# A change to a kernel

A Trainium2 kernel in raw Bass. Each change is traced through the code before it is run; then its result is given, and at the end why.

## The inputs

From the reference program:

~~~python
kernel_name = 'mk_conv_seq_d2_conv_nchw192_r2_f984e7'
~~~

The reference program's inputs, by name, type and shape:

~~~text
x: float32 [32, 96, 56, 56]
L0_conv_wg1: float32 [32, 96]
L0_conv_bn2_g: float32 [32]
L0_conv_bn2_b: float32 [32]
L0_conv_bn2_m: float32 [32]
L0_conv_bn2_v: float32 [32]
L0_conv_wg2: float32 [32, 32]
L0_conv_bg2: float32 [32]
L0_conv_beta: float32 [1]
L0_conv_w1d: float32 [96, 96, 3]
L0_conv_b1d: float32 [96]
L0_conv_bn1_g: float32 [96]
L0_conv_bn1_b: float32 [96]
L0_conv_bn1_m: float32 [96]
L0_conv_bn1_v: float32 [96]
L1_conv_w1: float32 [24, 96]
L1_conv_gamma: float32 [24]
L1_conv_beta: float32 [24]
L1_conv_running_mean: float32 [24]
L1_conv_running_var: float32 [24]
L1_conv_w2: float32 [864, 24]
L1_conv_b2: float32 [864]
L1_conv_bias: float32 [96]
~~~

## The kernel

This version passes the check below.

~~~python
from contextlib import ExitStack
import concourse.bass as bass
from concourse import mybir
NIMG, C, H, W = 32, 96, 56, 56
HW = H * W
P = 128
QUAD = 32
PER = C // QUAD
GROUP = P // QUAD
NGROUP = NIMG // GROUP
TILES = NGROUP * PER
DCT = 7
BLK = H // DCT
CELLS = DCT * DCT
NF = 32
RED = 24
HID = 32
TAPS = 4
LEFT_UP, UP, RIGHT_UP, LEFT = 0, 1, 2, 3
EPS = 1e-05
ROUND = 12582912.0
PAD = W
BANK = 512
IN_BUFS = 9
OUT_BUFS = 4
VECTOR_ROWS, MIXED_ROWS, ARRAY_ROWS = 27, 15, 14
TOP_B = VECTOR_ROWS
TOP_A = VECTOR_ROWS + MIXED_ROWS
CHUNK_A = (ARRAY_ROWS + 1) // 2
CHUNK_B = (MIXED_ROWS + 1) // 2
BANK_A, BANK_B, BANK_D, BANK_S = 0, 2, 4, 7
AHEAD = 5
QUARTER = HW // 4
GATE_HALF = QUARTER // 2
HEAD_FOLDED = (0, 4, 3)
HEAD_PART = 5
ONCE = (4, 5)
E_GATE1 = 0
E_GATE2 = E_GATE1 + NF
E_CHAN = E_GATE2 + NF
E_GATE = E_CHAN + 5
E_HID = E_GATE + 6
E_END = E_HID + 4
N_ONES = 0
N_SHIFT = N_ONES + NF
N_TRI = N_SHIFT + 2 * NF
N_EDGE = N_TRI + NF
N_CHAN = N_EDGE + 2
N_BASIS = N_CHAN + C
N_TAP = N_BASIS + CELLS
N_END = N_TAP + TAPS * C
W_BIAS = 0
W_MIX = W_BIAS + PER
W_HIDE = W_MIX + PER * C
W_IDENT = W_HIDE + HID
W_IMAGE = W_IDENT + P
W_PICK = W_IMAGE + GROUP
W_SPREAD = W_PICK + (2 * PER - 1) * QUAD
W_END = W_SPREAD + PER * P
S_MIXED = 0
S_TOTAL = S_MIXED + GROUP
S_HIDDEN = S_TOTAL + GROUP
S_TAPS = S_HIDDEN + GROUP
S_SPREAD = S_TAPS + TAPS * GROUP
S_MASK = S_SPREAD + PER * TAPS * GROUP
S_FILT = S_MASK + GROUP
S_GATE2 = S_FILT + PER * CELLS
S_SUM = S_GATE2 + 1
S_BOUNDS = S_SUM + 1
S_LATER = S_BOUNDS + 2
S_ABOVE = S_LATER + C
S_END = S_ABOVE + C
def build(nc, x, early, narrow, wide, out):
    fp32 = mybir.dt.float32
    ALU = mybir.AluOpType
    ACT = mybir.ActivationFunctionType
    AX = mybir.AxisListType
    x_tiles = x.rearrange("n c h w -> (n c) (h w)").rearrange("(g p t) f -> g t p f", p=P, t=PER)
    out_tiles = out.rearrange("n c h w -> (n c) (h w)").rearrange("(g p t) f -> g t p f", p=P, t=PER)
    x_image0 = x[0, :, :, :].rearrange("c h w -> c (h w)").rearrange("(q t) (j f) -> t j q f", t=PER, j=GROUP)
    with ExitStack() as ctx:
        def sb(name, shape):
            return ctx.enter_context(nc.sbuf_tensor(name, shape, fp32))
        def sem(name):
            return ctx.enter_context(nc.semaphore(name))
        xin = sb("xin", [P, IN_BUFS, PAD + HW])
        xout = sb("xout", [P, OUT_BUFS, HW])
        halves = sb("halves", [P, 2, DCT, BLK * W // 2])
        gate_one = sb("gate_one", [QUAD, PER, E_END])
        gate_w = sb("gate_w", [P, PER, P])
        gate_in = sb("gate_in", [P, E_HID - E_GATE2])
        early_sb = sb("early_sb", [C, E_END - E_GATE2])
        narrow_sb = sb("narrow_sb", [NF, N_END])
        wide_sb = sb("wide_sb", [P, W_END])
        zeros = sb("zeros", [P, BANK])
        stats = sb("stats", [P, 2, PER, CELLS])
        sums = sb("sums", [P, 2 * PER])
        by_image = sb("by_image", [P, 2, PER, GROUP])
        lift = sb("lift", [C, GROUP])
        total = sb("total", [C, GROUP])
        hidden = sb("hidden", [HID, GROUP])
        taps = sb("taps", [C, TAPS, GROUP])
        spread = sb("spread", [P, PER * TAPS, GROUP])
        coef = sb("coef", [P, 2, PER, TAPS])
        diag = sb("diag", [P, 2, TAPS, P])
        edges = sb("edges", [P, 3, TOP_A])
        expo = sb("expo", [P, 1])
        rs_chan = sb("rs_chan", [C, 1])
        rs_gate = sb("rs_gate", [P, 1])
        rs_hid = sb("rs_hid", [HID, 1])
        a_chan = sb("a_chan", [C, 1])
        b_chan = sb("b_chan", [C, 1])
        a_gate = sb("a_gate", [P, 1])
        b_gate = sb("b_gate", [P, 1])
        a_hid = sb("a_hid", [HID, 1])
        b_hid = sb("b_hid", [HID, 1])
        gate_sum = sb("gate_sum", [P, 1])
        gate_act = sb("gate_act", [NF, 1])
        xg = sb("xg", [NF, 1])
        inv_s = sb("inv_s", [NF, 1])
        share = sb("share", [NF, 1])
        count = sb("count", [NF, 1])
        bounds = sb("bounds", [NF, 2])
        hit = sb("hit", [NF, C])
        chosen = sb("chosen", [NF, PER, QUAD])
        chosen_rows = sb("chosen_rows", [NF, PER, GROUP, QUAD])
        w_gate2 = gate_in[:, 0:NF]
        gate_par = gate_in[:, E_GATE - E_GATE2:E_HID - E_GATE2]
        chan_par = early_sb[:, E_CHAN - E_GATE2:E_GATE - E_GATE2]
        hid_par = early_sb[0:HID, E_HID - E_GATE2:E_END - E_GATE2]
        ones = narrow_sb[:, N_ONES:N_SHIFT]
        shift = narrow_sb[:, N_SHIFT:N_TRI].rearrange("p (a b) -> p a b", a=2)
        tri = narrow_sb[:, N_TRI:N_EDGE]
        edge = narrow_sb[:, N_EDGE:N_CHAN]
        chan = narrow_sb[:, N_CHAN:N_BASIS]
        basis = narrow_sb[:, N_BASIS:N_TAP]
        w_tap = narrow_sb[:, N_TAP:N_END].rearrange("p (k c) -> p k c", k=TAPS)
        bias = wide_sb[:, W_BIAS:W_MIX]
        w_mix = wide_sb[:, W_MIX:W_HIDE].rearrange("p (t c) -> p t c", t=PER)
        w_hid = wide_sb[0:C, W_HIDE:W_IDENT]
        ident = wide_sb[:, W_IDENT:W_IMAGE]
        image_of = wide_sb[:, W_IMAGE:W_PICK]
        pick = [wide_sb[:, W_PICK + (PER - 1 - t) * QUAD:W_PICK + (PER - 1 - t) * QUAD + C] for t in range(PER)]
        to_rows = wide_sb[0:C, W_SPREAD:W_END].rearrange("p (t r) -> p t r", t=PER)
        image0 = xout[:, OUT_BUFS - 1, 0:PER * QUARTER].rearrange("p (t f) -> p t f", t=PER)
        banks = ctx.enter_context(nc.psum_tensor("banks", [P, 8, BANK], fp32))
        acc_a = banks[:, BANK_A:BANK_B, :].rearrange("p b f -> p (b f)")[:, BANK - CHUNK_A * W:BANK + (ARRAY_ROWS - CHUNK_A) * W]
        acc_b = banks[:, BANK_B:BANK_D, :].rearrange("p b f -> p (b f)")[:, BANK - CHUNK_B * W:BANK + (MIXED_ROWS - CHUNK_B) * W]
        acc_d = banks[:, BANK_D:BANK_S, :].rearrange("p b f -> p (b f)")[:, 0:VECTOR_ROWS * W]
        small = banks[:, BANK_S, :]
        p_mixed = small[0:C, S_MIXED:S_TOTAL]
        p_total = small[0:C, S_TOTAL:S_HIDDEN]
        p_hidden = small[0:HID, S_HIDDEN:S_TAPS]
        p_taps = small[0:C, S_TAPS:S_SPREAD].rearrange("p (k n) -> p k n", k=TAPS)
        p_spread = small[:, S_SPREAD:S_MASK].rearrange("p (a n) -> p a n", n=GROUP)
        p_mask = small[:, S_MASK:S_FILT]
        p_filt = small[:, S_FILT:S_GATE2]
        p_gate2 = small[0:NF, S_GATE2:S_SUM]
        p_s = small[0:NF, S_SUM:S_BOUNDS]
        p_bounds = small[0:NF, S_BOUNDS:S_LATER]
        p_later = small[0:NF, S_LATER:S_ABOVE]
        p_above = small[0:NF, S_ABOVE:S_END]
        def grid(k):
            return xin[:, k % IN_BUFS, :].rearrange("p (r c) -> p r c", c=W)
        def result(k):
            return xout[:, k % OUT_BUFS, :].rearrange("p (r c) -> p r c", c=W)
        def above_rows(k, first, end):
            return xin[:, k % IN_BUFS, first * W:end * W]
        def weight(k, which):
            return coef[:, k // PER % 2, k % PER, which:which + 1]
        def window(first, end, which):
            rows = slice(first + 1, end + 1) if which == LEFT else slice(first, end)
            if which == RIGHT_UP:
                return rows, slice(1, W), slice(0, W - 1)
            return rows, slice(0, W - 1), slice(1, W)
        gate_copied = sem("gate_copied")
        gate_one_in = sem("gate_one_in")
        early_in = sem("early_in")
        narrow_in = sem("narrow_in")
        wide_in = sem("wide_in")
        image0_in = [sem(f"image0_in_{t}") for t in range(PER)]
        part_in = sem("part_in")
        loaded = [sem(f"loaded_{b}") for b in range(IN_BUFS)]
        stored = [sem(f"stored_{b}") for b in range(OUT_BUFS)]
        zeroed = sem("zeroed")
        gate_zeroed = sem("gate_zeroed")
        gate_placed = sem("gate_placed")
        pad_zeroed = sem("pad_zeroed")
        expo_set = sem("expo_set")
        rsqrt_done = sem("rsqrt_done")
        fold = sem("fold")
        folded = sem("folded")
        gate_mm = sem("gate_mm")
        gate_relu = sem("gate_relu")
        gate2_mm = sem("gate2_mm")
        gate_tanh = sem("gate_tanh")
        xg_done = sem("xg_done")
        s_mm = sem("s_mm")
        assign = sem("assign")
        counted = sem("counted")
        bounds_mm = sem("bounds_mm")
        hit_done = sem("hit_done")
        later_mm = sem("later_mm")
        chosen_done = sem("chosen_done")
        rows_chosen = sem("rows_chosen")
        filt_mm = sem("filt_mm")
        mask_set = sem("mask_set")
        once_folded = sem("once_folded")
        twice_folded = sem("twice_folded")
        cells_done = sem("cells_done")
        weighed = sem("weighed")
        summed = sem("summed")
        sums_done = sem("sums_done")
        total_mm = sem("total_mm")
        lift_done = sem("lift_done")
        total_done = sem("total_done")
        hidden_mm = sem("hidden_mm")
        hidden_done = sem("hidden_done")
        taps_mm = sem("taps_mm")
        gained_done = sem("gained_done")
        spread_mm = sem("spread_mm")
        spread_done = sem("spread_done")
        coef_done = sem("coef_done")
        diag_done = sem("diag_done")
        seeded_a = sem("seeded_a")
        seeded_b = sem("seeded_b")
        seeded_d = sem("seeded_d")
        conv_a = sem("conv_a")
        conv_b = sem("conv_b")
        a_out = sem("a_out")
        b_out = sem("b_out")
        tap0_done = sem("tap0_done")
        tap2_done = sem("tap2_done")
        d_out = sem("d_out")
        edge_begun = sem("edge_begun")
        edge_out = sem("edge_out")
        block = ctx.enter_context(nc.Block())
        @block.sync
        def _(sp):
            sp.dma_start(early_sb[:, :], early[:, E_GATE2:E_END]).then_inc(early_in, 16)
            sp.dma_start(gate_one[:, :, :], early.rearrange("(q t) e -> q t e", t=PER)).then_inc(gate_one_in, 16)
            for t in range(PER):
                sp.dma_start(image0[:, t, :], x_image0[t]).then_inc(image0_in[t], 16)
            sp.dma_start(narrow_sb[:, :], narrow).then_inc(narrow_in, 16)
            def load(k, first=0, end=H):
                return sp.dma_start(xin[:, k % IN_BUFS, PAD + first * W:PAD + end * W],
                                    x_tiles[k // PER, k % PER][:, first * W:end * W])
            def store(k, first=0, end=H):
                sp.dma_start(out_tiles[k // PER, k % PER][:, first * W:end * W],
                             xout[:, k % OUT_BUFS, first * W:end * W]).then_inc(stored[k % OUT_BUFS], 16)
            load(0).then_inc(loaded[0], 16)
            load(1).then_inc(loaded[1], 16)
            load(2, 0, HEAD_PART * BLK).then_inc(part_in, 16)
            load(2, HEAD_PART * BLK, H).then_inc(loaded[2], 16)
            sp.dma_start(wide_sb[:, :], wide).then_inc(wide_in, 16)
            for k in range(PER, IN_BUFS):
                load(k).then_inc(loaded[k], 16)
            for k in range(TILES - 1):
                sp.wait_ge(b_out, k + 1)
                sp.wait_ge(edge_out, k + 1)
                if k + IN_BUFS < TILES:
                    load(k + IN_BUFS).then_inc(loaded[k % IN_BUFS], 16)
                sp.wait_ge(d_out, k + 1)
                sp.wait_ge(a_out, k + 1)
                store(k)
            k = TILES - 1
            sp.wait_ge(a_out, TILES)
            store(k, TOP_A, H)
            sp.wait_ge(d_out, TILES)
            sp.wait_ge(edge_out, TILES)
            store(k, 0, TOP_B)
            sp.wait_ge(b_out, TILES)
            store(k, TOP_B, TOP_A)
            for b in range(OUT_BUFS):
                parts = 2 if b == k % OUT_BUFS else 0
                sp.wait_ge(stored[b], 16 * (TILES // OUT_BUFS + parts))
        @block.gpsimd
        def _(pool):
            eng = nc.gpsimd
            eng.memset(gate_w[:, :, :], 0.0).then_inc(gate_zeroed, 1)
            eng.memset(expo[:, :], -0.5).then_inc(expo_set, 1)
            pool.wait_ge(expo_set, 1)
            pool.wait_ge(fold, 3)
            eng.tensor_tensor(rs_gate[:, :], b_gate[:, :], expo[:, 0:1], ALU.pow).then_inc(rsqrt_done, 1)
            eng.tensor_tensor(rs_chan[:, :], b_chan[:, :], expo[0:C, :], ALU.pow).then_inc(rsqrt_done, 1)
            eng.tensor_tensor(rs_hid[:, :], b_hid[:, :], expo[0:HID, 0:1], ALU.pow).then_inc(rsqrt_done, 1)
            def fold_once(j, end=DCT):
                cells = xin[:, j % IN_BUFS, PAD:].rearrange("p (a h f) -> p a h f", a=DCT, h=2)[:, 0:end, :, :]
                eng.tensor_tensor(halves[:, j % 2, 0:end, :], cells[:, :, 0, :], cells[:, :, 1, :],
                                  ALU.add).then_inc(once_folded, 1)
            def fold_twice(j):
                cells = halves[:, j % 2, :, :].rearrange("p a (h f) -> p a h f", h=2)
                eng.tensor_tensor(cells[:, :, 0, :], cells[:, :, 0, :], cells[:, :, 1, :],
                                  ALU.add).then_inc(twice_folded, 1)
            pool.wait_ge(loaded[1], 16)
            pool.wait_ge(counted, 1)
            fold_once(1, HEAD_FOLDED[1])
            pool.wait_ge(part_in, 16)
            fold_once(2, HEAD_FOLDED[2])
            for j in ONCE:
                pool.wait_ge(loaded[j], 16)
                pool.wait_ge(cells_done, j - 1 if j == 4 else 2)
                fold_once(j)
            for k in range(TILES):
                pool.wait_ge(coef_done, k // PER + 1)
                pool.wait_ge(pad_zeroed, 1)
                if k >= OUT_BUFS:
                    pool.wait_ge(stored[k % OUT_BUFS], 16 * (k // OUT_BUFS))
                pool.wait_ge(loaded[k % IN_BUFS], 16 * (k // IN_BUFS + 1))
                rows = grid(k)[:, 0:TOP_A, 0:2]
                each = coef[:, k // PER % 2, k % PER, UP:RIGHT_UP + 1].rearrange("p (r c) -> p r c", r=1)
                eng.tensor_tensor(edges[:, 0:2, :].rearrange("p c r -> p r c"), rows, each.broadcast_to([P, TOP_A, 2]),
                                  ALU.mult).then_inc(edge_begun, 1)
                pool.wait_ge(edge_begun, 2 * k + 1)
                eng.tensor_tensor(edges[:, 2, :], edges[:, 0, :], edges[:, 1, :], ALU.add).then_inc(edge_begun, 1)
                pool.wait_ge(edge_begun, 2 * k + 2)
                eng.tensor_tensor(result(k)[:, 0:TOP_A, 0], edges[:, 2, :],
                                  bias[:, k % PER:k % PER + 1].broadcast_to([P, TOP_A]), ALU.add).then_inc(edge_out, 1)
                j = k + AHEAD + 1
                if j < TILES:
                    pool.wait_ge(loaded[j % IN_BUFS], 16 * (j // IN_BUFS + 1))
                    pool.wait_ge(cells_done, j - 1)
                    fold_once(j)
                    pool.wait_ge(once_folded, j - 1)
                    fold_twice(j)
        @block.vector
        def _(dve):
            vec = nc.vector
            vec.memset(zeros[:, :], 0.0).then_inc(zeroed, 1)
            vec.memset(xin[:, :, 0:PAD], 0.0).then_inc(pad_zeroed, 1)
            dve.wait_ge(early_in, 16)
            for j in range(GROUP):
                vec.tensor_copy(gate_in[QUAD * j:QUAD * (j + 1), :], early_sb[0:NF, 0:E_HID - E_GATE2]).then_inc(gate_copied, 1)
            vec.tensor_scalar(b_chan[:, :], chan_par[:, 4:5], EPS, None, ALU.add).then_inc(fold, 1)
            vec.tensor_scalar(b_hid[:, :], hid_par[:, 3:4], EPS, None, ALU.add).then_inc(fold, 1)
            dve.wait_ge(gate_copied, GROUP)
            vec.tensor_scalar(b_gate[:, :], gate_par[:, 3:4], EPS, None, ALU.add).then_inc(fold, 1)
            dve.wait_ge(gate_zeroed, 1)
            dve.wait_ge(gate_one_in, 16)
            for j in range(GROUP):
                vec.tensor_copy(gate_w[QUAD * j:QUAD * (j + 1), :, NF * j:NF * (j + 1)],
                                gate_one[:, :, E_GATE1:E_GATE2]).then_inc(gate_placed, 1)
            dve.wait_ge(rsqrt_done, 1)
            vec.tensor_tensor(a_gate[:, :], gate_par[:, 0:1], rs_gate[:, :], ALU.mult).then_inc(fold, 1)
            dve.wait_ge(fold, 4)
            vec.tensor_tensor(b_gate[:, :], gate_par[:, 2:3], a_gate[:, :], ALU.mult).then_inc(fold, 1)
            dve.wait_ge(fold, 5)
            vec.tensor_tensor(b_gate[:, :], gate_par[:, 1:2], b_gate[:, :], ALU.subtract).then_inc(folded, 1)
            dve.wait_ge(rsqrt_done, 3)
            vec.tensor_tensor(a_chan[:, :], chan_par[:, 2:3], rs_chan[:, :], ALU.mult).then_inc(fold, 1)
            vec.tensor_tensor(b_chan[:, :], chan_par[:, 0:1], chan_par[:, 1:2], ALU.subtract).then_inc(fold, 1)
            vec.tensor_tensor(a_hid[:, :], hid_par[:, 0:1], rs_hid[:, :], ALU.mult).then_inc(fold, 1)
            dve.wait_ge(fold, 8)
            vec.tensor_tensor(b_chan[:, :], b_chan[:, :], a_chan[:, :], ALU.mult).then_inc(fold, 1)
            vec.tensor_tensor(b_hid[:, :], hid_par[:, 2:3], a_hid[:, :], ALU.mult).then_inc(fold, 1)
            dve.wait_ge(fold, 10)
            vec.tensor_tensor(b_chan[:, :], b_chan[:, :], chan_par[:, 3:4], ALU.add).then_inc(folded, 1)
            vec.tensor_tensor(b_hid[:, :], hid_par[:, 1:2], b_hid[:, :], ALU.subtract).then_inc(folded, 1)
            vec.tensor_scalar(a_hid[:, :], a_hid[:, :], 1.0 / HW, None, ALU.mult).then_inc(folded, 1)
            def cells_of(j, first=0, end=DCT):
                return stats[:, 0, j % PER, first * DCT:end * DCT].rearrange("p (a c) -> p a c", c=DCT)
            def sum_direct(j, first=0, end=DCT):
                return vec.tensor_reduce(cells_of(j, first, end),
                                         xin[:, j % IN_BUFS, PAD + first * BLK * W:PAD + end * BLK * W].rearrange(
                                             "p (a b c d) -> p a c b d", b=BLK, c=DCT, d=BLK), AX.XY, ALU.add)
            def sum_once_folded(j, folds, end=DCT):
                dve.wait_ge(once_folded, folds)
                return vec.tensor_reduce(cells_of(j, 0, end), halves[:, j % 2, 0:end, :].rearrange(
                    "p a (b c d) -> p a c b d", c=DCT, d=BLK), AX.XY, ALU.add)
            def sum_twice_folded(j):
                dve.wait_ge(twice_folded, j - AHEAD)
                return vec.tensor_reduce(cells_of(j), halves[:, j % 2, :, 0:BLK * W // 4].rearrange(
                    "p a (b c d) -> p a c b d", c=DCT, d=BLK), AX.XY, ALU.add)
            def sum_ahead(j):
                if j in ONCE:
                    sum_once_folded(j, j - 1).then_inc(cells_done, 1)
                else:
                    sum_twice_folded(j).then_inc(cells_done, 1)
            def of_image(n):
                return p_mask.rearrange("p (a n) -> p a n", a=1).broadcast_to([P, n, GROUP])
            def weigh_cells(g):
                dve.wait_ge(cells_done, PER * (g + 1))
                vec.tensor_tensor(stats[:, 1, :, :].rearrange("p t c -> p (t c)"),
                                  stats[:, 0, :, :].rearrange("p t c -> p (t c)"), p_filt, ALU.mult).then_inc(weighed, 1)
                dve.wait_ge(weighed, g + 1)
                vec.tensor_reduce(sums[:, :], stats[:, :, :, :].rearrange("p k t c -> p (k t) c"), AX.X,
                                  ALU.add).then_inc(summed, 1)
                dve.wait_ge(summed, g + 1)
                vec.tensor_tensor(by_image[:, :, :, :].rearrange("p k t n -> p (k t) n"),
                                  sums[:, :].rearrange("p (a n) -> p a n", n=1).broadcast_to([P, 2 * PER, GROUP]),
                                  of_image(2 * PER), ALU.mult).then_inc(sums_done, 1)
            def total_step(g):
                dve.wait_ge(lift_done, g + 1)
                vec.scalar_tensor_tensor(out=total[:, :], in0=lift[:, :], scalar=1.0, in1=p_total,
                                         op0=ALU.add, op1=ALU.mult).then_inc(total_done, 1)
            def gained_step(g):
                dve.wait_ge(taps_mm, g + 1)
                vec.scalar_tensor_tensor(out=taps[:, :, :],
                                         in0=lift[:, :].rearrange("p (k n) -> p k n", k=1).broadcast_to([C, TAPS, GROUP]),
                                         scalar=1.0, in1=p_taps, op0=ALU.add, op1=ALU.mult).then_inc(gained_done, 1)
            def coef_steps(g):
                dve.wait_ge(spread_mm, g + 1)
                vec.tensor_tensor(spread[:, :, :], p_spread, image_of.rearrange("p (a n) -> p a n", a=1).broadcast_to(
                    [P, PER * TAPS, GROUP]), ALU.mult).then_inc(spread_done, 1)
                dve.wait_ge(spread_done, g + 1)
                if g > 1:
                    dve.wait_ge(edge_out, PER * (g - 1))
                vec.tensor_reduce(coef[:, g % 2, :, :].rearrange("p t k -> p (t k)"), spread[:, :, :],
                                  AX.X, ALU.add).then_inc(coef_done, 1)
            dve.wait_ge(gate_tanh, 1)
            vec.tensor_scalar(xg[:, :], gate_act[:, :], 0.0, gate_par[0:NF, 5:6], ALU.max, ALU.add).then_inc(xg_done, 1)
            dve.wait_ge(s_mm, 1)
            vec.reciprocal(inv_s[:, :], p_s).then_inc(assign, 1)
            dve.wait_ge(assign, 1)
            vec.tensor_scalar(share[:, :], xg[:, :], inv_s[:, 0:1], float(C), ALU.mult, ALU.mult).then_inc(assign, 1)
            dve.wait_ge(assign, 2)
            vec.tensor_scalar(count[:, :], share[:, :], ROUND, -ROUND, ALU.add, ALU.add).then_inc(counted, 1)
            dve.wait_ge(loaded[0], 16)
            sum_direct(0, 0, 4)
            dve.wait_ge(narrow_in, 16)
            dve.wait_ge(bounds_mm, 1)
            vec.tensor_tensor(bounds[:, :], p_bounds, edge, ALU.add).then_inc(assign, 1)
            dve.wait_ge(assign, 3)
            vec.tensor_scalar(p_above, chan, bounds[:, 0:1], None, ALU.is_ge).then_inc(assign, 1)
            dve.wait_ge(assign, 4)
            vec.scalar_tensor_tensor(out=hit[:, :], in0=chan, scalar=bounds[:, 1:2], in1=p_above,
                                     op0=ALU.is_lt, op1=ALU.mult).then_inc(hit_done, 1)
            sum_direct(0, 4, DCT).then_inc(cells_done, 1)
            dve.wait_ge(loaded[1], 16)
            sum_direct(1, HEAD_FOLDED[1], DCT)
            dve.wait_ge(later_mm, 1)
            vec.scalar_tensor_tensor(out=chosen[:, :, :].rearrange("p t q -> p (t q)"), in0=p_later, scalar=0.5,
                                     in1=hit[:, :], op0=ALU.is_lt, op1=ALU.mult).then_inc(chosen_done, 1)
            sum_once_folded(1, 1, HEAD_FOLDED[1]).then_inc(cells_done, 1)
            dve.wait_ge(part_in, 16)
            sum_direct(2, HEAD_FOLDED[2], HEAD_PART)
            dve.wait_ge(loaded[2], 16)
            sum_direct(2, HEAD_PART, DCT)
            sum_once_folded(2, 2, HEAD_FOLDED[2]).then_inc(cells_done, 1)
            dve.wait_ge(mask_set, 1)
            dve.wait_ge(filt_mm, 1)
            weigh_cells(0)
            dve.wait_ge(loaded[PER], 16)
            sum_direct(PER, 0, 3)
            total_step(0)
            sum_direct(PER, 3, 5)
            gained_step(0)
            sum_direct(PER, 5, DCT).then_inc(cells_done, 1)
            dve.wait_ge(wide_in, 16)
            coef_steps(0)
            dve.wait_ge(coef_done, 1)
            dve.wait_ge(pad_zeroed, 1)
            vec.tensor_scalar(acc_d, above_rows(0, 0, VECTOR_ROWS), weight(0, UP), bias[:, 0:1],
                              ALU.mult, ALU.add).then_inc(seeded_d, 1)
            d_rows = acc_d.rearrange("p (r c) -> p r c", c=W)
            b_rows = acc_b.rearrange("p (r c) -> p r c", c=W)
            def tap(k, which):
                irows, cols, ocols = window(0, VECTOR_ROWS, which)
                if which == LEFT_UP:
                    dve.wait_ge(seeded_d, k + 1)
                elif which == RIGHT_UP:
                    dve.wait_ge(tap0_done, k + 1)
                else:
                    dve.wait_ge(tap2_done, k + 1)
                    if k >= OUT_BUFS:
                        dve.wait_ge(stored[k % OUT_BUFS], 16 * (k // OUT_BUFS))
                to = result(k)[:, 0:VECTOR_ROWS, ocols] if which == LEFT else d_rows[:, :, ocols]
                return vec.scalar_tensor_tensor(out=to, in0=grid(k)[:, irows, cols], scalar=weight(k, which),
                                                in1=d_rows[:, :, ocols], op0=ALU.mult, op1=ALU.add)
            def finish_mixed(k):
                irows, cols, ocols = window(TOP_B, TOP_A, LEFT)
                dve.wait_ge(conv_b, k + 1)
                if k >= OUT_BUFS:
                    dve.wait_ge(stored[k % OUT_BUFS], 16 * (k // OUT_BUFS))
                vec.scalar_tensor_tensor(out=result(k)[:, TOP_B:TOP_A, ocols], in0=grid(k)[:, irows, cols],
                                         scalar=weight(k, LEFT), in1=b_rows[:, :, ocols],
                                         op0=ALU.mult, op1=ALU.add).then_inc(b_out, 1)
            for k in range(TILES):
                g, t = k // PER, k % PER
                ahead = g + 1 < NGROUP
                if k > 0:
                    finish_mixed(k - 1)
                tap(k, LEFT_UP).then_inc(tap0_done, 1)
                if k == 0:
                    sum_ahead(AHEAD - 1)
                if t == 2 and ahead:
                    gained_step(g + 1)
                tap(k, RIGHT_UP).then_inc(tap2_done, 1)
                if t == 1 and ahead:
                    total_step(g + 1)
                if t == 2 and ahead:
                    coef_steps(g + 1)
                tap(k, LEFT).then_inc(d_out, 1)
                if k + AHEAD < TILES:
                    sum_ahead(k + AHEAD)
                if t == 0 and ahead:
                    weigh_cells(g + 1)
            finish_mixed(TILES - 1)
        @block.scalar
        def _(act):
            sca = nc.scalar
            act.wait_ge(zeroed, 1)
            sca.activation(gate_act[:, :], zeros[0:NF, 0:1], ACT.Tanh)
            act.wait_ge(folded, 1)
            act.wait_ge(gate_mm, 1)
            sca.activation(acc_a, acc_a, ACT.Relu, bias=b_gate[:, :], scale=a_gate[:, :],
                           accum_out=gate_sum[:, :]).then_inc(gate_relu, 1)
            act.wait_ge(gate2_mm, 1)
            sca.activation(gate_act[:, :], p_gate2, ACT.Tanh, bias=gate_par[0:NF, 4:5],
                           scale=1.0 / HW).then_inc(gate_tanh, 1)
            act.wait_ge(chosen_done, 1)
            sca.activation(chosen_rows[:, :, :, :],
                           chosen[:, :, :].rearrange("p t (j q) -> p t j q", j=1).broadcast_to([NF, PER, GROUP, QUAD]),
                           ACT.Copy).then_inc(rows_chosen, 1)
            act.wait_ge(wide_in, 16)
            act.wait_ge(filt_mm, 1)
            sca.activation(p_mask, image_of, ACT.Copy).then_inc(mask_set, 1)
            def lift_relu(g):
                act.wait_ge(total_mm, g + 1)
                sca.activation(lift[:, :], p_mixed, ACT.Relu, bias=b_chan[:, :],
                               scale=a_chan[:, :]).then_inc(lift_done, 1)
            def hidden_relu(g):
                act.wait_ge(hidden_mm, g + 1)
                sca.activation(hidden[:, :], p_hidden, ACT.Relu, bias=b_hid[:, :],
                               scale=a_hid[:, :]).then_inc(hidden_done, 1)
            def diagonals(k):
                act.wait_ge(coef_done, k // PER + 1)
                for which in (LEFT_UP, RIGHT_UP, LEFT):
                    ins = sca.activation(diag[:, k % 2, which, :], ident, ACT.Copy, scale=weight(k, which))
                ins.then_inc(diag_done, 1)
            def seed(k, acc, first, end):
                act.wait_ge(loaded[k % IN_BUFS], 16 * (k // IN_BUFS + 1))
                return sca.activation(acc, above_rows(k, first, end), ACT.Identity, bias=bias[:, k % PER:k % PER + 1],
                                      scale=weight(k, UP))
            def seed_a(k):
                if k > 0:
                    act.wait_ge(a_out, k)
                seed(k, acc_a, TOP_A, H).then_inc(seeded_a, 1)
            def seed_b(k):
                if k > 0:
                    act.wait_ge(b_out, k)
                seed(k, acc_b, TOP_B, TOP_A).then_inc(seeded_b, 1)
            def seed_d(k):
                act.wait_ge(d_out, k)
                seed(k, acc_d, 0, VECTOR_ROWS).then_inc(seeded_d, 1)
            def finish_array(k):
                act.wait_ge(conv_a, k + 1)
                if k >= OUT_BUFS:
                    act.wait_ge(stored[k % OUT_BUFS], 16 * (k // OUT_BUFS))
                sca.activation(xout[:, k % OUT_BUFS, TOP_A * W:], acc_a, ACT.Copy).then_inc(a_out, 1)
            act.wait_ge(folded, 4)
            lift_relu(0)
            hidden_relu(0)
            act.wait_ge(pad_zeroed, 1)
            diagonals(0)
            seed_a(0)
            for k in range(TILES):
                g, t = k // PER, k % PER
                seed_b(k)
                if t == 1 and g + 1 < NGROUP:
                    lift_relu(g + 1)
                finish_array(k)
                if t == 1 and g + 1 < NGROUP:
                    hidden_relu(g + 1)
                if k + 1 < TILES:
                    diagonals(k + 1)
                    seed_a(k + 1)
                    seed_d(k + 1)
        @block.tensor
        def _(pe):
            mm = nc.tensor.matmul
            def warm(products, columns=GATE_HALF):
                for _ in range(products):
                    mm(banks[:, BANK_D, 0:columns], zeros[:, 0:P], zeros[:, 0:columns], start=True, stop=True)
            pe.wait_ge(zeroed, 1)
            for b in range(BANK_B, BANK_D):
                mm(banks[:, b, :], zeros[:, 0:P], zeros[:, :], start=True, stop=True)
            warm(1)
            pe.wait_ge(gate_placed, GROUP)
            for t in range(PER):
                pe.wait_ge(image0_in[t], 16)
                for half in range(2):
                    part = slice(GATE_HALF * half, GATE_HALF * (half + 1))
                    ins = mm(acc_a[:, part], gate_w[:, t, :], image0[:, t, part], start=(t == 0), stop=(t == PER - 1))
            ins.then_inc(gate_mm, 1)
            pe.wait_ge(gate_relu, 1)
            mm(p_gate2, w_gate2, gate_sum[:, :], start=True, stop=True).then_inc(gate2_mm, 1)
            pe.wait_ge(narrow_in, 16)
            pe.wait_ge(xg_done, 1)
            mm(p_s, ones, xg[:, :], start=True, stop=True).then_inc(s_mm, 1)
            pe.wait_ge(counted, 1)
            for b in range(2):
                ins = mm(p_bounds[:, b:b + 1], shift[:, b, :], count[:, :], start=True, stop=True)
            ins.then_inc(bounds_mm, 1)
            pe.wait_ge(hit_done, 1)
            mm(p_later, tri, hit[:, :], start=True, stop=True).then_inc(later_mm, 1)
            pe.wait_ge(rows_chosen, 1)
            for t in range(PER):
                ins = mm(p_filt[:, CELLS * t:CELLS * (t + 1)],
                         chosen_rows[:, t, :, :].rearrange("p j q -> p (j q)"), basis,
                         start=True, stop=True)
            ins.then_inc(filt_mm, 1)
            def mix(g):
                pe.wait_ge(sums_done, g + 1)
                for t in range(PER):
                    mm(p_mixed, w_mix[:, t, :], by_image[:, 1, t, :], start=(t == 0), stop=(t == PER - 1))
                for t in range(PER):
                    ins = mm(p_total, pick[t], by_image[:, 0, t, :], start=(t == 0), stop=(t == PER - 1))
                ins.then_inc(total_mm, 1)
            def hide(g):
                pe.wait_ge(total_done, g + 1)
                mm(p_hidden, w_hid, total[:, :], start=True, stop=True).then_inc(hidden_mm, 1)
            def make_taps(g):
                pe.wait_ge(hidden_done, g + 1)
                for which in range(TAPS):
                    ins = mm(p_taps[:, which, :], w_tap[:, which, :], hidden[:, :], start=True, stop=True)
                ins.then_inc(taps_mm, 1)
            def spread_taps(g):
                pe.wait_ge(gained_done, g + 1)
                for t in range(PER):
                    ins = mm(p_spread[:, TAPS * t:TAPS * (t + 1), :], to_rows[:, t, :], taps[:, :, :],
                             start=True, stop=True)
                ins.then_inc(spread_mm, 1)
            def add_tap(k, acc, top, first, end, which):
                irows, cols, ocols = window(top + first, top + end, which)
                to = acc.rearrange("p (r c) -> p r c", c=W)[:, first:end, ocols]
                return mm(to, diag[:, k % 2, which, :], grid(k)[:, irows, cols],
                          start=False, stop=(which == LEFT), skip_group_check=True)
            def array_taps(k, chunk):
                for which in (LEFT_UP, RIGHT_UP, LEFT):
                    ins = add_tap(k, acc_a, TOP_A, *[(0, CHUNK_A), (CHUNK_A, ARRAY_ROWS)][chunk], which)
                return ins
            def mixed_taps(k, chunk):
                for which in (LEFT_UP, RIGHT_UP):
                    ins = add_tap(k, acc_b, TOP_B, *[(0, CHUNK_B), (CHUNK_B, MIXED_ROWS)][chunk], which)
                return ins
            warm(2)
            pe.wait_ge(wide_in, 16)
            mix(0)
            hide(0)
            make_taps(0)
            spread_taps(0)
            for k in range(TILES):
                g, t = k // PER, k % PER
                ahead = g + 1 < NGROUP
                pe.wait_ge(diag_done, k + 1)
                pe.wait_ge(seeded_a, k + 1)
                array_taps(k, 0)
                if t == 1 and ahead:
                    mix(g + 1)
                array_taps(k, 1).then_inc(conv_a, 1)
                pe.wait_ge(seeded_b, k + 1)
                if t == 2 and ahead:
                    spread_taps(g + 1)
                mixed_taps(k, 0)
                if t == 1 and ahead:
                    hide(g + 1)
                mixed_taps(k, 1).then_inc(conv_b, 1)
                if t == 1 and ahead:
                    make_taps(g + 1)
def constants():
    import numpy as np
    low_x = [0, 0, 1, 1, 0, 2, 2, 1, 2, 0, 3, 4, 0, 1, 3, 0, 1, 2, 3, 4, 5, 0, 1, 2, 3, 4, 5, 6, 1, 2, 3, 4]
    low_y = [0, 1, 0, 1, 2, 0, 1, 2, 2, 3, 0, 0, 4, 3, 1, 5, 4, 3, 2, 1, 0, 6, 5, 4, 3, 2, 1, 0, 6, 5, 4, 3]
    def wave(freq):
        f = np.array(freq, np.float64)[:, None]
        r = np.cos(np.pi * f * (np.arange(DCT)[None, :] + 0.5) / DCT) / np.sqrt(DCT)
        return np.where(f == 0, r, r * np.sqrt(2.0))
    k = np.zeros((NF, N_END), np.float32)
    k[:, N_ONES:N_SHIFT] = 1.0
    low, high = np.zeros((NF, NF)), np.zeros((NF, NF))
    for i in range(NF - 1):
        low[i, i + 1] = 1.0
        high[i, i] = 1.0
        high[i, NF - 1] = -1.0
    k[:, N_SHIFT:N_SHIFT + NF] = low
    k[:, N_SHIFT + NF:N_TRI] = high
    k[NF - 1, N_EDGE + 1] = C
    k[:, N_TRI:N_EDGE] = np.tril(np.ones((NF, NF)), -1)
    rows = np.arange(P)
    for t in range(PER):
        k[:, N_CHAN + QUAD * t:N_CHAN + QUAD * (t + 1)] = PER * np.arange(QUAD) + t
    basis = wave(low_x)[:, :, None] * wave(low_y)[:, None, :]
    k[:, N_BASIS:N_TAP] = basis.reshape(NF, CELLS) / (BLK * BLK)
    w = np.zeros((P, W_END), np.float32)
    w[:, W_IDENT:W_IMAGE] = np.eye(P)
    w[:, W_IMAGE:W_PICK] = rows[:, None] // QUAD == np.arange(GROUP)
    w[:, W_PICK + (PER - 1) * QUAD:][:, :QUAD] = rows[:, None] % QUAD == np.arange(QUAD)
    for t in range(PER):
        w[QUAD * t:QUAD * (t + 1), W_SPREAD + P * t:W_SPREAD + P * (t + 1)] = np.arange(QUAD)[:, None] == rows % QUAD
    return k, w
def kernel(x, L0_conv_wg1, L0_conv_bn2_g, L0_conv_bn2_b, L0_conv_bn2_m, L0_conv_bn2_v, L0_conv_wg2,
           L0_conv_bg2, L0_conv_beta, L0_conv_w1d, L0_conv_b1d, L0_conv_bn1_g, L0_conv_bn1_b, L0_conv_bn1_m,
           L0_conv_bn1_v, L1_conv_w1, L1_conv_gamma, L1_conv_beta, L1_conv_running_mean,
           L1_conv_running_var, L1_conv_w2, L1_conv_b2, L1_conv_bias):
    import numpy as np
    import concourse.bacc as bacc
    from concourse.bass_utils import run_bass_kernel_spmd as run
    a = np.asarray
    by_tile = lambda v: v.reshape((QUAD, PER) + v.shape[1:]).swapaxes(0, 1).reshape(v.shape)
    narrow, wide = constants()
    early = np.zeros((C, E_END), np.float32)
    early[:, E_GATE1:E_GATE2] = a(L0_conv_wg1).T
    early[:NF, E_GATE2:E_CHAN] = a(L0_conv_wg2).T
    early[:, E_CHAN:E_GATE] = by_tile(np.stack([a(L0_conv_b1d), a(L0_conv_bn1_m), a(L0_conv_bn1_g),
                                                a(L0_conv_bn1_b), a(L0_conv_bn1_v)], axis=1))
    early[:NF, E_GATE:E_HID] = np.stack([a(L0_conv_bn2_g), a(L0_conv_bn2_b), a(L0_conv_bn2_m), a(L0_conv_bn2_v),
                                         a(L0_conv_bg2), np.repeat(a(L0_conv_beta), NF)], axis=1)
    early[:RED, E_HID:E_END] = np.stack([a(L1_conv_gamma), a(L1_conv_beta), a(L1_conv_running_mean),
                                         a(L1_conv_running_var)], axis=1)
    early[RED:HID, E_END - 1] = 1.0
    early[RED, E_HID + 1] = 1.0
    make = np.zeros((HID, TAPS, C), np.float32)
    make[:RED] = by_tile(a(L1_conv_w2).reshape(C, 9, RED)).transpose(2, 1, 0)[:, :TAPS]
    make[RED] = by_tile(a(L1_conv_b2).reshape(C, 9)).T[:TAPS]
    narrow[:, N_TAP:N_END] = make.reshape(HID, TAPS * C)
    mix = by_tile(a(L0_conv_w1d)[:, :, 1]).T.reshape(QUAD, PER * C)
    wide[:, W_BIAS:W_MIX] = np.tile(a(L1_conv_bias).reshape(QUAD, PER), (GROUP, 1))
    wide[:, W_MIX:W_HIDE] = np.tile(mix, (GROUP, 1))
    wide[:C, W_HIDE:W_HIDE + RED] = by_tile(a(L1_conv_w1).T)
    arrays = {"x": a(x), "early": early, "narrow": narrow, "wide": wide}
    arrays = {name: np.ascontiguousarray(v) for name, v in arrays.items()}
    nc = bacc.Bacc("TRN2", target_bir_lowering=False, num_devices=1)
    args = [nc.dram_tensor(name, v.shape, mybir.dt.float32, kind="ExternalInput").ap() for name, v in arrays.items()]
    out = nc.dram_tensor("out", (NIMG, C, H, W), mybir.dt.float32, kind="ExternalOutput").ap()
    build(nc, *args, out)
    r = run(nc, [arrays], core_ids=[0])
    return r.results[0]["out"]
~~~

## The check

Each version is built for the chip and then run in the instruction-level simulator with its race detector on. The run must end, and the outputs must be finite and agree with the reference within bounds. A version can fail by a data race, a semaphore race, a deadlock, NaN or inf, wrong values, a read of memory that it has not written, or a refusal by the build. The simulator fills memory that was never written with NaN and refuses most reads of bytes that still belong to an earlier tile. The race detector takes semaphore waits and drains, with what follows from them, as order. Queue order serves between TensorE's matmuls and transposes, except in the row-tile case below; on another engine it does not order a compute instruction's write after an earlier compute instruction's read, whatever the distance. It also counts as data races, when nothing orders them, two engines on one PSUM bank and 32-partition quadrant, reads included; two matmuls from different row tiles of one tiling mode into one bank and quadrant; and two Pool instructions in which different Q7 cores both read or both write the same 16 partitions, the cores being counted from each operand's start partition. A wait on an engine's compute instruction covers its earlier compute instructions. Most reads of SBUF or PSUM bytes last written under another tensor's name are refused, padding included.

## Change 1, to the kernel above

~~~diff
--- before.py
+++ after.py
@@ -103,7 +103,6 @@
         spread = sb("spread", [P, PER * TAPS, GROUP])
         coef = sb("coef", [P, 2, PER, TAPS])
         diag = sb("diag", [P, 2, TAPS, P])
-        edges = sb("edges", [P, 3, TOP_A])
         expo = sb("expo", [P, 1])
         rs_chan = sb("rs_chan", [C, 1])
         rs_gate = sb("rs_gate", [P, 1])
@@ -207,6 +206,7 @@
         mask_set = sem("mask_set")
         once_folded = sem("once_folded")
         twice_folded = sem("twice_folded")
+        thrice_folded = sem("thrice_folded")
         cells_done = sem("cells_done")
         weighed = sem("weighed")
         summed = sem("summed")
@@ -232,7 +232,6 @@
         tap0_done = sem("tap0_done")
         tap2_done = sem("tap2_done")
         d_out = sem("d_out")
-        edge_begun = sem("edge_begun")
         edge_out = sem("edge_out")
         block = ctx.enter_context(nc.Block())
         @block.sync
@@ -257,7 +256,7 @@
                 load(k).then_inc(loaded[k], 16)
             for k in range(TILES - 1):
                 sp.wait_ge(b_out, k + 1)
-                sp.wait_ge(edge_out, k + 1)
+                sp.wait_ge(edge_out, 2 * k + 2)
                 if k + IN_BUFS < TILES:
                     load(k + IN_BUFS).then_inc(loaded[k % IN_BUFS], 16)
                 sp.wait_ge(d_out, k + 1)
@@ -267,9 +266,10 @@
             sp.wait_ge(a_out, TILES)
             store(k, TOP_A, H)
             sp.wait_ge(d_out, TILES)
-            sp.wait_ge(edge_out, TILES)
+            sp.wait_ge(edge_out, 2 * TILES - 1)
             store(k, 0, TOP_B)
             sp.wait_ge(b_out, TILES)
+            sp.wait_ge(edge_out, 2 * TILES)
             store(k, TOP_B, TOP_A)
             for b in range(OUT_BUFS):
                 parts = 2 if b == k % OUT_BUFS else 0
@@ -288,10 +288,9 @@
                 cells = xin[:, j % IN_BUFS, PAD:].rearrange("p (a h f) -> p a h f", a=DCT, h=2)[:, 0:end, :, :]
                 eng.tensor_tensor(halves[:, j % 2, 0:end, :], cells[:, :, 0, :], cells[:, :, 1, :],
                                   ALU.add).then_inc(once_folded, 1)
-            def fold_twice(j):
-                cells = halves[:, j % 2, :, :].rearrange("p a (h f) -> p a h f", h=2)
-                eng.tensor_tensor(cells[:, :, 0, :], cells[:, :, 0, :], cells[:, :, 1, :],
-                                  ALU.add).then_inc(twice_folded, 1)
+            def fold_again(j, rows, done):
+                cells = halves[:, j % 2, :, 0:2 * rows * W].rearrange("p a (h f) -> p a h f", h=2)
+                eng.tensor_tensor(cells[:, :, 0, :], cells[:, :, 0, :], cells[:, :, 1, :], ALU.add).then_inc(done, 1)
             pool.wait_ge(loaded[1], 16)
             pool.wait_ge(counted, 1)
             fold_once(1, HEAD_FOLDED[1])
@@ -302,27 +301,15 @@
                 pool.wait_ge(cells_done, j - 1 if j == 4 else 2)
                 fold_once(j)
             for k in range(TILES):
-                pool.wait_ge(coef_done, k // PER + 1)
-                pool.wait_ge(pad_zeroed, 1)
-                if k >= OUT_BUFS:
-                    pool.wait_ge(stored[k % OUT_BUFS], 16 * (k // OUT_BUFS))
-                pool.wait_ge(loaded[k % IN_BUFS], 16 * (k // IN_BUFS + 1))
-                rows = grid(k)[:, 0:TOP_A, 0:2]
-                each = coef[:, k // PER % 2, k % PER, UP:RIGHT_UP + 1].rearrange("p (r c) -> p r c", r=1)
-                eng.tensor_tensor(edges[:, 0:2, :].rearrange("p c r -> p r c"), rows, each.broadcast_to([P, TOP_A, 2]),
-                                  ALU.mult).then_inc(edge_begun, 1)
-                pool.wait_ge(edge_begun, 2 * k + 1)
-                eng.tensor_tensor(edges[:, 2, :], edges[:, 0, :], edges[:, 1, :], ALU.add).then_inc(edge_begun, 1)
-                pool.wait_ge(edge_begun, 2 * k + 2)
-                eng.tensor_tensor(result(k)[:, 0:TOP_A, 0], edges[:, 2, :],
-                                  bias[:, k % PER:k % PER + 1].broadcast_to([P, TOP_A]), ALU.add).then_inc(edge_out, 1)
                 j = k + AHEAD + 1
                 if j < TILES:
                     pool.wait_ge(loaded[j % IN_BUFS], 16 * (j // IN_BUFS + 1))
                     pool.wait_ge(cells_done, j - 1)
                     fold_once(j)
                     pool.wait_ge(once_folded, j - 1)
-                    fold_twice(j)
+                    fold_again(j, 2, twice_folded)
+                    pool.wait_ge(twice_folded, j - AHEAD)
+                    fold_again(j, 1, thrice_folded)
         @block.vector
         def _(dve):
             vec = nc.vector
@@ -367,15 +354,15 @@
                 dve.wait_ge(once_folded, folds)
                 return vec.tensor_reduce(cells_of(j, 0, end), halves[:, j % 2, 0:end, :].rearrange(
                     "p a (b c d) -> p a c b d", c=DCT, d=BLK), AX.XY, ALU.add)
-            def sum_twice_folded(j):
-                dve.wait_ge(twice_folded, j - AHEAD)
-                return vec.tensor_reduce(cells_of(j), halves[:, j % 2, :, 0:BLK * W // 4].rearrange(
-                    "p a (b c d) -> p a c b d", c=DCT, d=BLK), AX.XY, ALU.add)
+            def sum_thrice_folded(j):
+                dve.wait_ge(thrice_folded, j - AHEAD)
+                return vec.tensor_reduce(cells_of(j), halves[:, j % 2, :, 0:W].rearrange(
+                    "p a (c d) -> p a c d", d=BLK), AX.X, ALU.add)
             def sum_ahead(j):
                 if j in ONCE:
                     sum_once_folded(j, j - 1).then_inc(cells_done, 1)
                 else:
-                    sum_twice_folded(j).then_inc(cells_done, 1)
+                    sum_thrice_folded(j).then_inc(cells_done, 1)
             def of_image(n):
                 return p_mask.rearrange("p (a n) -> p a n", a=1).broadcast_to([P, n, GROUP])
             def weigh_cells(g):
@@ -403,8 +390,6 @@
                 vec.tensor_tensor(spread[:, :, :], p_spread, image_of.rearrange("p (a n) -> p a n", a=1).broadcast_to(
                     [P, PER * TAPS, GROUP]), ALU.mult).then_inc(spread_done, 1)
                 dve.wait_ge(spread_done, g + 1)
-                if g > 1:
-                    dve.wait_ge(edge_out, PER * (g - 1))
                 vec.tensor_reduce(coef[:, g % 2, :, :].rearrange("p t k -> p (t k)"), spread[:, :, :],
                                   AX.X, ALU.add).then_inc(coef_done, 1)
             dve.wait_ge(gate_tanh, 1)
@@ -539,10 +524,24 @@
             def seed_b(k):
                 if k > 0:
                     act.wait_ge(b_out, k)
+                    act.wait_ge(edge_out, 2 * k)
                 seed(k, acc_b, TOP_B, TOP_A).then_inc(seeded_b, 1)
             def seed_d(k):
                 act.wait_ge(d_out, k)
+                act.wait_ge(edge_out, 2 * k - 1)
                 seed(k, acc_d, 0, VECTOR_ROWS).then_inc(seeded_d, 1)
+            def edge_b(k):
+                act.wait_ge(conv_b, k + 1)
+                if k >= OUT_BUFS:
+                    act.wait_ge(stored[k % OUT_BUFS], 16 * (k // OUT_BUFS))
+                sca.activation(result(k)[:, TOP_B:TOP_A, 0], acc_b.rearrange("p (r c) -> p r c", c=W)[:, :, 0],
+                               ACT.Copy).then_inc(edge_out, 1)
+            def edge_d(k):
+                act.wait_ge(tap2_done, k + 1)
+                if k >= OUT_BUFS:
+                    act.wait_ge(stored[k % OUT_BUFS], 16 * (k // OUT_BUFS))
+                sca.activation(result(k)[:, 0:TOP_B, 0], acc_d.rearrange("p (r c) -> p r c", c=W)[:, :, 0],
+                               ACT.Copy).then_inc(edge_out, 1)
             def finish_array(k):
                 act.wait_ge(conv_a, k + 1)
                 if k >= OUT_BUFS:
@@ -556,6 +555,8 @@
             seed_a(0)
             for k in range(TILES):
                 g, t = k // PER, k % PER
+                if k > 0:
+                    edge_b(k - 1)
                 seed_b(k)
                 if t == 1 and g + 1 < NGROUP:
                     lift_relu(g + 1)
@@ -565,7 +566,10 @@
                 if k + 1 < TILES:
                     diagonals(k + 1)
                     seed_a(k + 1)
+                edge_d(k)
+                if k + 1 < TILES:
                     seed_d(k + 1)
+            edge_b(TILES - 1)
         @block.tensor
         def _(pe):
             mm = nc.tensor.matmul
~~~

### Trace

1. The hunks, in order.
- `edges` (SBUF) is removed.
- Semaphore `thrice_folded` is added and `edge_begun` removed.
- Sync queue: the loop waits `edge_out >= 2k+2`; the tail waits `2*TILES-1` before rows 0..27 and `2*TILES` before rows 27..42.
- Pool: `fold_twice` becomes `fold_again(j, rows, done)` on `halves`. The column-0 block goes, with its waits on `coef_done`, `pad_zeroed`, `stored`, `loaded[k]` and `edge_begun`. A third fold increments `thrice_folded`.
- Vector: `sum_thrice_folded` reduces `halves[:, j % 2, :, 0:W]`; `coef_steps` loses its `edge_out` wait.
- Scalar: `seed_b` and `seed_d` gain `edge_out` waits. New `edge_b` and `edge_d` copy column 0 of `acc_b` and `acc_d` (PSUM) into `xout`; `edge_b(k - 1)` stands before `seed_b(k)`, `edge_d(k)` before `seed_d(k + 1)`, and `edge_b(TILES - 1)` last.

2. Banks. `acc_d` starts at `BANK_D` = 4 and holds 27*56 = 1512 floats: banks 4, 5 and 6 (1512 > 1024), on all 128 partitions, so all four quadrants. `acc_b` spans 1024 floats from bank 2, sliced `BANK - CHUNK_B * W` = 512 - 448 = 64 up to 512 + 7*56 = 904: banks 2 and 3. Column 0 of `acc_d` lies at floats 0, 56, ..., 1456, which reach all three banks. Column 0 of `acc_b` reaches both of its banks.

3. Counting `edge_out`. ScalarE issues `edge_d(0)`, `edge_b(0)`, `edge_d(1)`, ..., so `edge_d(k)` is increment 2k+1 and `edge_b(k)` is 2k+2. `seed_d(1)` waits 1, which is `edge_d(0)`. `seed_b(1)` waits 2, which is `edge_b(0)`. For k = 12, `seed_d(12)` waits 23 = `edge_d(11)` and `seed_b(12)` waits 24 = `edge_b(11)`. The tail waits 47 = `edge_d(23)` and 48 = `edge_b(23)`. One engine makes every increment, so each count names one instruction. The same-engine seed-after-read orders are covered by these waits.

4. Does `edge_d(k)` share a bank with VectorE? Its waits are `act.wait_ge(tap2_done, k + 1)` and, for k >= 4, `stored`. `tap2_done` is incremented by `tap(k, RIGHT_UP)`. The next tap on VectorE is `tap(k, LEFT)`, which waits `dve.wait_ge(tap2_done, k + 1)` and reads `in1=d_rows[:, :, ocols]`, columns 1..55 of `acc_d`, banks 4 to 6. Both instructions are released by the same count. Its completion is `d_out`.

5. Does anything order `tap(0, LEFT)` before `edge_d(0)`? Before `edge_d(0)` ScalarE runs `seed_b(0)` (waits `loaded[0]`), `finish_array(0)` (waits `conv_a >= 1`), `diagonals(1)` (`coef_done >= 1`) and `seed_a(1)` (`a_out >= 1`, `loaded[1]`). `conv_a >= 1` follows from `diag_done` and `seeded_a`, which lead back to `coef_steps(0)` on VectorE, earlier than any tap. The wait `act.wait_ge(d_out, k)` sits inside `seed_d(1)`, which is issued after `edge_d(0)`. So this direction is open.

6. Does anything order `edge_d(0)` before `tap(0, LEFT)`? Between the two taps at k = 0, t = 0, VectorE runs neither `total_step` nor `coef_steps`. The tap waits only on `tap2_done`, and after the change VectorE has no wait on `edge_out` at all. A middle trip behaves alike: at k = 11 (t = 2), `coef_steps(4)` waits `spread_mm`, which TensorE raises after `seeded_b >= 12`, and `seed_b(11)` precedes `edge_d(11)`. At k = 23 the same gap stands. The bytes differ (column 0 against 1..55) and both are reads, but the check counts two engines on one bank and quadrant, reads included. The Trainium skill, page "PSUM — Partial Sum Buffer", reports the collision error for a ScalarE read with a VectorE read on one bank and quadrant, even at disjoint columns. This is a bank conflict from tile 0.

7. `edge_b(k)` against `finish_mixed(k)`. Both wait `conv_b >= k + 1`. `finish_mixed` reads `in1=b_rows[:, :, ocols]` in banks 2 and 3 and increments `b_out`. `act.wait_ge(b_out, k)` stands in `seed_b(k)`, issued after `edge_b(k - 1)`. For tile 0: `edge_b(0)` follows `seed_d(1)`, which waits `d_out >= 1`, but `finish_mixed(0)` comes after `tap(0, LEFT)` on VectorE, so that wait does not cover it. `finish_mixed(0)` has no wait on `edge_out`. A second unordered pair, on banks 2 and 3, later than the first in program order.

8. Values of column 0. For `acc_d`: the seed gives UP plus bias on all columns, RIGHT_UP writes `slice(0, W - 1)`, which includes column 0, and LEFT_UP (in `acc_d`) and LEFT (in `xout`) write columns 1..55. That is the sum the removed Pool block formed. For `acc_b` the seed and the RIGHT_UP matmul give the same, complete at `conv_b`. Rows 0..27 and 27..42 cover `TOP_A`. ScalarE may read PSUM and write SBUF in fp32, and shapes [128, 27] and [128, 15] match on both sides. `xout` slot reuse is guarded by the `stored` waits in both functions.

9. The folds. `halves[:, s, a, :]` holds 8*56/2 = 224 floats, four rows. `fold_again(j, 2, ...)` takes 0:224, the old second fold, leaving two rows in 0:112. `fold_again(j, 1, ...)` takes 0:112 and leaves one row in 0:56. The reduce over `d` = 8 gives [128, 7, 7], the shape of `cells_of(j)`. Counts: j = 6 waits `twice_folded >= 1`, j = 23 waits 18; `sum_thrice_folded(6)` at k = 1 waits 1. `once_folded` is 4 after the head, so j = 6 makes 5 = j - 1. Each fold waits on the one before it. All operands start at partition 0.

10. Removed Pool waits. Pool no longer reads `coef`, `bias`, the pad or `xout`. `fold_once(j)` overwrites slot j % 2 after `cells_done >= j - 1`, the sum of tile j - 2: for j = 6 that is 5, raised by `sum_ahead(4)`. Reload of `xin` slot j waits `b_out >= j + 1`, after `sum_ahead(j)` on VectorE, which waited on the folds. The dropped wait in `coef_steps` guarded Pool's reads of `coef`; ScalarE's reads for group g - 2 lie before `seed_b`, which `spread_mm` follows through `seeded_b`.

11. Deadlock? `edge_d(k)` needs `tap(k, RIGHT_UP)`, which needs `seeded_d >= k + 1`, issued a trip earlier, and at t = 2 `gained_step`, fed by `taps_mm` from trip t = 1. `edge_b(k - 1)` needs `conv_b >= k`, fed by `seed_b(k - 1)` and at t = 1 `hide`, which needs `lift_relu` of that same earlier trip. `stored` for tile k - 4 needs only older edges. No cycle appears.

12. Weighing. Counts, values, folds and liveness close. Two unordered cross-engine PSUM pairs remain, both missing an order on every schedule: `edge_d(0)` with `tap(0, LEFT)` on banks 4 to 6 comes first, then `edge_b(0)` with `finish_mixed(0)` on banks 2 and 3. The detector should report the bank conflict as a data race at tile 0.

Verdict before the run: it fails with a data race (chance of passing: 4 in 100).

### Result

The version failed with a data race.

~~~text
PsumBankConflict: PSUM bank conflict (core 0): Activation READ(banks) and the earlier DVE READ(banks) both use PSUM bank 4, partitions 0-31, and nothing orders them: the earlier instruction is DVE instruction #54 and engine Activation is only synchronized with DVE instructions through #53.
Prior Instruction I-454 : DVE TensorScalarPtr wait:S[tap2_done]>=1 out=[dt.float32@xout_set+1:[[12544, 128], [56, 27], [1, 55]]] in=[dt.float32@xin_set+56:[[28728, 128], [56, 27], [1, 55]], dt.float32@coef_set+3:[[24, 128], [1, 1]], dt.float32@banks_set+2049:[[4096, 128], [56, 27], [1, 55]]] op0=AluOpType.mult reverse0=False op1=AluOpType.add reverse1=False apply_transpose=False is_tensor_scalar_addr=False is_scalar_tensor_tensor=True is_tensor_tensor_scan=False negate_second_output=False  update:S[d_out]++1
Current Instruction I-855 : ACT Activation wait:S[tap2_done]>=1 out=[dt.float32@xout_set:[[12544, 128], [56, 27]]] in=[dt.float32@banks_set+2048:[[4096, 128], [56, 27]], 0, 1, 0] func=ActivationFunctionType.Copy  update:S[edge_out]++1
~~~

## Trying a fix

Steps 4 to 6 found this: ACT I-855 is `edge_d(0)`, DVE I-454 (#54) is `tap(0, LEFT)`, both released by `tap2_done >= 1` on bank 4. Step 7 names the same slip for `edge_b`. Waiting on `d_out` and `b_out` supplies both orders.

~~~diff
--- before.py
+++ after.py
@@ -532,5 +532,5 @@
                 seed(k, acc_d, 0, VECTOR_ROWS).then_inc(seeded_d, 1)
             def edge_b(k):
-                act.wait_ge(conv_b, k + 1)
+                act.wait_ge(b_out, k + 1)
                 if k >= OUT_BUFS:
                     act.wait_ge(stored[k % OUT_BUFS], 16 * (k // OUT_BUFS))
@@ -538,5 +538,5 @@
                                ACT.Copy).then_inc(edge_out, 1)
             def edge_d(k):
-                act.wait_ge(tap2_done, k + 1)
+                act.wait_ge(d_out, k + 1)
                 if k >= OUT_BUFS:
                     act.wait_ge(stored[k % OUT_BUFS], 16 * (k // OUT_BUFS))
~~~

`d_out >= k + 1` places `edge_d(k)` after `tap(k, LEFT)`, and `b_out >= k + 1` places `edge_b(k)` after `finish_mixed(k)` and, through it, `conv_b`. The next VectorE accesses follow the seeds, which wait on `edge_out`. The following seeds already needed the same counts, and the last copies need only VectorE work that never waits on `edge_out`, so no cycle appears. The values stay unchanged. A hidden fault elsewhere is the remaining, small risk. Chance of passing: 92 in 100.

The patched version passed the check.

The run confirms that the two waits clear the reported pair and the pair of step 7; it is a simulator run, the patched version was not run on a chip. The patch cures the fault, giving up the copies' overlap with `tap(k, LEFT)` and `finish_mixed(k)`. Waits on `edge_out` before those two would also serve. In the forecast, "never waits on `edge_out`" holds only directly: `tap(23, LEFT)` waits on `stored[3]`, whose store waited for `edge_out >= 40`. No run tested either wait alone.

## Why change 1 failed

The rule stands in the check and in the Trainium skill, "PSUM — Partial Sum Buffer": two engines may not use one bank and quadrant at once, reads at disjoint columns included. Before the change the LEFT tap met no ScalarE read, because Pool computed column 0 from SBUF and `seed_d` waited on `d_out`.

A chip would be harmed when the reads overlap: that page reports error status 1004 and mostly wrong data for colliding readers.

The trace in hindsight. Steps 4 to 6 decided it, and they hold. In step 10, "no longer reads" is wrong for `xout`, which Pool wrote before the change and never read. The second pair, of step 7, was never reported by itself, because the check stopped at the first conflict; the patched version orders it as well. The patch leaves the third fold and the dropped `coef_steps` wait untouched, so the passing run bears out steps 9 and 10 on them in the simulator.

To carry over. When a PSUM read is given to a second engine, list the banks it touches and check that a wait places it wholly before or after every other engine's access to those banks and quadrants, reads at other columns included. Two readers released by the same semaphore count are not ordered against each other.
